# A change to a kernel

A Trainium2 kernel in raw Bass. Each change is traced through the code before it is run; then its result is given, and at the end why.

## The inputs

From the reference program:

~~~python
kernel_name = 'mk_conv_attn_hybrid_d2_conv_nhwc512_r2_d53e91'
~~~

The reference program's inputs, by name, type and shape:

~~~text
x: float32 [4, 32, 32, 256]
L0_conv_W_theta: float32 [256, 32]
L0_conv_b_theta: float32 [32]
L0_conv_W_phi: float32 [256, 32]
L0_conv_b_phi: float32 [32]
L0_conv_W_g: float32 [256, 32]
L0_conv_b_g: float32 [32]
L0_conv_W_out: float32 [32, 256]
L0_conv_b_out: float32 [256]
L1_attn_w_qkv: float32 [768, 256]
L1_attn_w_out: float32 [256, 256]
L1_attn_b_out: float32 [256]
L1_ffn_W_gate: float32 [256, 16]
L1_ffn_W1: float32 [16, 256, 512]
L1_ffn_W2: float32 [16, 512, 256]
~~~

## The kernel

This version passes the check below. Parts that the changes do not touch are left out, as marked.

~~~python
from contextlib import ExitStack
import concourse.bass as bass
from concourse import mybir
P = 128
ALU = mybir.AluOpType
ACT = mybir.ActivationFunctionType
AX = mybir.AxisListType
F32 = mybir.dt.float32
BF16 = mybir.dt.bfloat16
I32 = mybir.dt.int32
U32 = mybir.dt.uint32
HEADS = 8
PINV_ITERS = 6
EPS_LN = 1e-5
QUADS = 4
class Chain:
    def __init__(self, sem, per_pass=0):
        self.sem, self.per_pass, self.n = sem, per_pass, 0
    def link(self, eng, ins, i=None):
        self.n += 1
        ins.then_inc(self.sem, 1)
        eng.wait_ge(self.sem, self.n if i is None else i * self.per_pass + self.n)
    def close(self):
        assert self.n == self.per_pass, ("steps of a pass", self.n)
def conv_attn_nystrom_moe_kernel(
    nc, x, w_theta, b_theta, w_phi, b_phi, w_g, b_g, w_out0, b_out0, w_qkv, w_out1, b_out1, w_gate, w1, w2, out,
):
    B, HH, WW, D = x.shape
    N = HH * WW
    T = B * N
    NT = N // P
    TT = T // P
    KC = D // P
    F = w_theta.shape[1]
    HD = D // HEADS
    M = P
    RUN = N // M
    GH = P // HD
    NG = HEADS // GH
    E, _, H = w1.shape
    HC = H // P
    BLOCKS = 2 * T // P + E
    SLOT_ROWS = 2 * T
    HALF = N // 2
    assert F == HD == 32 and GH == NG * 2 == QUADS and HALF == 512 and NT == 8 and KC == 2
    x_rows = x.rearrange("b h w d -> (b h w) d")
    x_dram = x_rows.rearrange("(t p) d -> p t d", p=P)
    out_dram = out.rearrange("b h w d -> (b h w) d").rearrange("(t p) d -> p t d", p=P)
    xn2_dram = nc.dram_tensor("xn2_scratch", (T, D), F32, kind="Internal").ap()
    y_dram = nc.dram_tensor("y_scratch", (SLOT_ROWS, D), F32, kind="Internal").ap()
    with ExitStack() as ctx:
        def sb(name, shape, dt=F32):
            return ctx.enter_context(nc.sbuf_tensor(name, shape, dt))
        def sem(name):
            return ctx.enter_context(nc.semaphore(name))
        PS = ctx.enter_context(nc.psum_tensor("PS", [P, 8, 512], F32))
        ident = sb("ident", [P, P])
        stacked_ident = sb("stacked_ident", [P, HD])
        ones = sb("ones", [P, P])
        lower = sb("lower", [P, P])
        low = sb("low", [P, 5632])
        wT_qkv = low[:, 0:1536].rearrange("p (c n) -> p c n", c=KC)
        wT_out1 = low[:, 1536:2048].rearrange("p (c n) -> p c n", c=KC)
        w_tpg = low[:, 2048:2240].rearrange("p (c n) -> p c n", c=KC)
        xm = low[:, 2304:2560].rearrange("p (c m) -> p c m", c=KC)
        wo0_sb = low[:, 2560:2816]
        bias_col = sb("bias_col", [P, 1])
        bo0 = low[:, 2816:3072]
        bo1 = low[:, 3072:3328]
        wgate_sb = sb("wgate_sb", [P, KC, E])
        t2_all = sb("t2_all", [P, TT, D])
        logits = sb("logits", [P, TT, E])
        arena = sb("arena", [P, 32 * 1024])
        xs = arena[:, 0:2048].rearrange("p (t d) -> p t d", d=D)
        xb = arena[:, 2048:4096].rearrange("p (t d) -> p t d", d=D)
        x1 = arena[:, 4096:6144].rearrange("p (t d) -> p t d", d=D)
        xn = arena[:, 6144:8192].rearrange("p (t d) -> p t d", d=D)
        xT = arena[:, 8192:10240].rearrange("p (c n) -> p c n", c=KC)
        thT = arena[:, 10240:11264]
        phT = arena[:, 11264:12288]
        gT = arena[:, 12288:13312]
        Pm = arena[:, 13312:15360].rearrange("p (b n) -> p b n", b=2)
        PT = arena[:, 15360:17408].rearrange("p (b n) -> p b n", b=2)
        qT = arena[:, 17408:19456].rearrange("p (c n) -> p c n", c=KC)
# ... lines 85 to 88 left out
        RX = arena[:, 23552:25600].rearrange("p (g h r m) -> p g h r m", g=NG, h=GH, r=2)
        AT = arena[:, 26624:27648].rearrange("p (g n) -> p g n", g=NG)
# ... lines 91 to 98 left out
        OT = low[:, 4864:5376].rearrange("p (b n) -> p b n", b=2)
# ... lines 100 to 109 left out
        BW = BLOCKS + 4
# ... lines 111 to 123 left out
        gates = sb("gates", [P, TT, 2])
        prob_sum = sb("prob_sum", [P, 2, TT])
# ... lines 126 to 131 left out
        total = low[:, 0:512]
        run = low[:, 512:1024]
        ended = low[:, 0:BW * E].rearrange("p (n e) -> p n e", e=E)
        oh = low[:, 1024:1536].bitcast(BF16).rearrange("p (t k e) -> p t k e", k=2, e=E)
        both = low[:, 1536:1792].bitcast(BF16)
        weighed = low[:, 1536:2560].rearrange("p (t k e) -> p t k e", k=2, e=E)
        probs = low[:, 2560:3072].rearrange("p (t e) -> p t e", e=E)
        ST = 4
        hot_lo = low[:, 2560:3584].bitcast(BF16).rearrange("p (b j n) -> p b j n", b=2, j=2 * ST)
        hot_hi = low[:, 3584:4224].bitcast(BF16).rearrange("p (b j n) -> p b j n", b=2, j=2 * ST)
        hot_val = low[:, 4224:5504].bitcast(BF16).rearrange("p (b a j n) -> p b a j n", b=2, a=2, j=2 * ST)
        slot = sb("slot", [P, 4, BW])
        slot_i = sb("slot_i", [P, BW], I32)
        token_of = sb("token_of", [P, BW], I32)
        row_of = sb("row_of", [P, BW], I32)
        expert_of = sb("expert_of", [P, BW], I32)
        w1_sb = arena[:, 0:E * KC * H]
        w2_sb = arena[:, E * KC * H:E * (KC * H + HC * D)]
        gather_ix = sb("gather_ix", [P, 4], I32)
        scatter_ix = sb("scatter_ix", [P, 4], I32)
        xg = low[:, 0:1024].rearrange("p (b d) -> p b d", b=4)
        xgT = low[:, 1024:1536].rearrange("p (b c n) -> p b c n", b=2, c=KC)
        hb = low[:, 1536:2560].rearrange("p (b n) -> p b n", b=2)
        hT = low[:, 2560:3584].rearrange("p (b c n) -> p b c n", b=2, c=HC)
        y_sb = low[:, 3584:4608].rearrange("p (b d) -> p b d", b=4)
        y_in = arena[:, 0:2 * TT * D].rearrange("p (c t k d) -> p c t k d", c=8, k=2, d=D)
        consts_ready = sem("consts_ready")
        weights_loaded = sem("weights_loaded")
        raw_w_loaded = sem("raw_w_loaded")
        prep_mm = sem("prep_mm")
        prep_copied = sem("prep_copied")
        padded = sem("padded")
        pool_chain = Chain(sem("pool_chain"))
        dve_chain0 = Chain(sem("dve_chain0"))
        dve_steps = Chain(sem("dve_steps"), 45)
        dve_chain2 = Chain(sem("dve_chain2"))
        x_loaded = sem("x_loaded")
        xb_ready = sem("xb_ready")
# ... lines 170 to 208 left out
        xn2_stored = sem("xn2_stored")
# ... lines 210 to 220 left out
        gix = sem("gix")
        six = sem("six")
        xg_loaded = [sem(f"xg_loaded{u}") for u in range(4)]
        y_stored = [sem(f"y_stored{u}") for u in range(4)]
        xt_mm = sem("xt_mm")
        xgT_ready = sem("xgT_ready")
        h_mm = sem("h_mm")
        gelu_done = sem("gelu_done")
        ht_mm = sem("ht_mm")
        hT_ready = sem("hT_ready")
        y_mm = sem("y_mm")
        y_copied = sem("y_copied")
        y_back = [sem(f"y_back{c}") for c in range(8)]
        rows_ready = sem("rows_ready")
        out_stored = sem("out_stored")
        block = ctx.enter_context(nc.Block())
        pieces = [(p, g, None) for p in ("scores", "transpose", "norm 1", "norm inf", "start") for g in range(NG)]
        pieces += [(k, g, pair) for k in range(PINV_ITERS - 1) for g in range(NG) for pair in range(2)]
        pieces += [(PINV_ITERS - 1, g, None) for g in range(NG)]
        n_pieces = len(pieces)
        assert n_pieces == 4 * NT
        slot_pieces = {h: pieces[NG + 4 * h:NG + 4 * h + 4] for h in range(NT)}
        PIECE_BANK = {n + 1: (7, 1)[n] if n < NG else (1, 6)[n % 2] for n in range(n_pieces)}
        piece_no = {pg: n + 1 for n, pg in enumerate(pieces)}
        BULK = 24
        FIRST = 4
        UNIT_BANK = dict(enumerate([6, 7, 4, 5, 2, 3, 6, 7, 0, 1, 4, 5, 2, 3, 0, 1, 4, 5, 6, 7, 4, 5, 4, 5]))
        UNIT_BANK.update({-4: 4, -3: 5, -2: 6, -1: 7})
        UNIT_PREV = {6: 0, 7: 1, 10: 2, 11: 3, 12: 4, 13: 5, 14: 8, 15: 9, 20: 16, 21: 17, 22: 20, 23: 21}
# ... lines 250 to 252 left out
        UNITS = 3 * NT
        RAW = 13312
        def s_banks(u):
            return 4 if NT <= u < 2 * NT else (4, 6)[u % 2]
        passed = {e: sem(f"passed_{e}") for e in ("pool", "pe", "dve", "sp")}
        def apart(eng, name):
            eng.sem_inc(passed[name], 1)
        @block.gpsimd
        def _(pool):
# ... lines 262 to 279 left out
            def deviation(t, i):
                pool_steps.link(pool, pool.tensor_scalar(aggr[:, t, 2:3], aggr[:, t, 1:2], EPS_LN, None, ALU.add), i)
                return pool.tensor_tensor(aggr[:, t, 3:4], aggr[:, t, 2:3], minus_half[:], ALU.pow)
            def add_bias(j):
                pool.wait_ge(x_loaded, (j + 1) * 16)
                pool.tensor_tensor(xb, xs, bo0.unsqueeze(1).broadcast_to([P, NT, D]), ALU.add).then_inc(xb_ready, 1)
            add_bias(0)
            with pool.Fori(0, B) as i:
                for t in range(NT + 1):
                    if t < NT:
                        pool.wait_ge(x1_done, i * NT + t + 1)
                        apart(pool, "pool")
                        deviation(t, i).then_inc(dev_ready, 1)
                    if t >= 1:
                        pool.wait_ge(xn_ready, i * NT + t)
                        pool.tensor_tensor(x1[:, t - 1, :], x1[:, t - 1, :], bo1, ALU.add).then_inc(x1b_ready, 1)
                add_bias(i + 1)
                for t in range(NT):
                    pool.wait_ge(x2_done, i * NT + t + 1)
                    apart(pool, "pool")
                    deviation(t, i).then_inc(dev2_ready, 1)
                pool_steps.close()
                pool.wait_ge(xn2_ready, (i + 1) * NT)
                pool.dma_start(xn2_dram.rearrange("(b t p) d -> b p t d", p=P, t=NT)[i], xn).then_inc(xn2_stored, 16)
                pool.wait_ge(xn2_stored, (i + 1) * 16)
                pool.sem_inc(xn_free, 1)
            def gather(n, b):
                pool.tensor_copy(gather_ix[:, b:b + 1], token_of[:, bass.ds(n, 1)]).then_inc(gix, 1)
                pool.wait_ge(gix, n + 1)
                apart(pool, "pool")
                pool.indirect_dma_start(xg[:, b, :], None, xn2_dram,
                                        bass.IndirectOffsetOnAxis(ap=gather_ix[:, b:b + 1], axis=0)).then_inc(xg_loaded[b], 16)
            pool.wait_ge(tables_ready, 1)
            for n in range(3):
                gather(n, n)
            with pool.Fori(0, BLOCKS // 4) as i:
                for u in range(4):
                    pool.wait_ge(xt_mm, i * 4 + u + 1)
                    gather(i * 4 + u + 3, (u + 3) % 4)
                    pool.tensor_copy(scatter_ix[:, u:u + 1], row_of[:, bass.ds(i * 4 + u, 1)]).then_inc(six, 1)
                    pool.wait_ge(six, i * 4 + u + 1)
                    pool.wait_ge(y_copied, i * 4 + u + 3)
                    apart(pool, "pool")
                    pool.indirect_dma_start(y_dram, bass.IndirectOffsetOnAxis(ap=scatter_ix[:, u:u + 1], axis=0),
                                            y_sb[:, u, :], None, bounds_check=SLOT_ROWS - 1,
                                            oob_is_err=False).then_inc(y_stored[u], 16)
            for b in range(3):
                pool.wait_ge(xg_loaded[b], 16 * (BLOCKS // 4 + 1))
        @block.sync
        def _(sp):
            sp.wait_ge(padded, 1)
            c = lambda ap: ap.rearrange("(f o) -> f o", o=1)
            for dst, src in (
                *[(w_tpg[:, :, F * k:F * k + F], w.rearrange("(c p) f -> p c f", p=P)) for k, w in enumerate((w_theta, w_phi, w_g))],
                *[(bias_col[F * k:F * k + F, :], c(b)) for k, b in enumerate((b_theta, b_phi, b_g))],
# ... lines 335 to 337 left out
            ):
                sp.dma_start(dst, src).then_inc(weights_loaded, 16)
            sp.dma_start(arena[:, RAW:RAW + 6 * D].rearrange("p (r d) -> p r d", d=D),
                         w_qkv.rearrange("(r p) d -> p r d", p=P)).then_inc(raw_w_loaded, 16)
            sp.dma_start(arena[:, RAW + 6 * D:RAW + 8 * D].rearrange("p (r d) -> p r d", d=D),
                         w_out1.rearrange("(r p) d -> p r d", p=P)).then_inc(raw_w_loaded, 16)
            with sp.Fori(0, B) as i:
                sp.dma_start(xs, x_dram.rearrange("p (b t) d -> b p t d", t=NT)[i]).then_inc(x_loaded, 16)
                sp.wait_ge(x_loaded, (i + 1) * 16)
                sp.wait_ge(bulk_mm, i * BULK + FIRST)
                sp.wait_ge(xb_ready, i + 1)
                apart(sp, "sp")
            sp.sem_inc(x_loaded, 16)
            sp.wait_ge(sample_done, B)
            sp.wait_ge(xn2_stored, 16 * B)
            for e in range(E):
                sp.dma_start(w1_sb.rearrange("p (e c h) -> p e c h", e=E, c=KC)[:, e],
                             w1.rearrange("e (c p) h -> p e c h", p=P)[:, e]).then_inc(experts_loaded, 16)
                sp.dma_start(w2_sb.rearrange("p (e c d) -> p e c d", e=E, c=HC)[:, e],
                             w2.rearrange("e (c p) d -> p e c d", p=P)[:, e]).then_inc(experts_loaded, 16)
                sp.wait_ge(experts_loaded, 32 * (e + 1))
            for u in range(4):
                sp.wait_ge(y_stored[u], 16 * (BLOCKS // 4))
            for c in range(8):
                sp.dma_start(y_in[:, c], y_dram.rearrange("(c t p k) d -> c p t k d", c=8, t=4, k=2)[c]).then_inc(y_back[c], 16)
            for c in range(8):
                sp.wait_ge(rows_ready, c + 1)
                sp.dma_start(out_dram[:, 4 * c:4 * c + 4, :], t2_all[:, 4 * c:4 * c + 4, :]).then_inc(out_stored, 16)
            sp.wait_ge(out_stored, 16 * 8)
        def transposes(pe, dst_bank, srcs):
            for n, s in enumerate(srcs):
                mm = pe.transpose(PS[0:s.shape[1], dst_bank, n * P:n * P + s.shape[0]], s, ident[0:s.shape[0], 0:s.shape[0]])
            return mm
        @block.tensor
        def _(pe):
            pe.wait_ge(consts_ready, 1)
            pe.wait_ge(raw_w_loaded, 32)
            raw = arena[:, RAW:RAW + 8 * D].rearrange("p (r d) -> p r d", d=D)
            for n in range(4):
                srcs = [raw[:, r, c * P:(c + 1) * P] for r in (2 * n, 2 * n + 1) for c in range(KC)]
# ... lines 378 to 381 left out
            def bulk_free(n):
                if n in UNIT_PREV:
                    last = UNIT_PREV[n]
                    pe.wait_ge(bulk_act if last % 2 else bulk_dve, (act_count if last % 2 else dve_count)(i, last))
            def bulk_done(n):
                pe.wait_ge(bulk_dve, dve_count(i, n))
                pe.wait_ge(bulk_act, act_count(i, n))
            def turn(n, src, half):
                for c in range(KC):
                    bulk_free(n + c)
                    srcs = [src[:, 4 * half + t, c * P:(c + 1) * P] for t in range(4)]
                    transposes(pe, UNIT_BANK[n + c], srcs).then_inc(bulk_mm, 1)
            def project(bank, w, m, half, src):
                for c in range(KC):
                    mm = pe.matmul(PS[0:m, bank, :], w[c], src[:, c, half * 512:half * 512 + 512],
                                   start=c == 0, stop=c == KC - 1)
                return mm
            def project_tpg(half):
                project(6 + half, [w_tpg[:, c, :] for c in range(KC)], 3 * F, half, x0T).then_inc(tpg_mm, 1)
            def turn_g(j):
                pe.wait_ge(tpg_ready, j * 2 + 2)
                apart(pe, "pe")
                for t in range(NT):
                    mm = pe.transpose(PS[:, 0, t * F:(t + 1) * F], gT[0:F, t * P:(t + 1) * P], ident[0:F, 0:F])
                mm.then_inc(gt_mm, 1)
# ... lines 407 to 435 left out
            with pe.Fori(0, B) as i:
                def copied(u):
                    pe.wait_ge(t_act, i * UNITS + u + 1)
                    if u >= 2 * NT:
                        pe.wait_ge(t_dve, i * NT + u - 2 * NT + 1)
                def turn_probs(u, k):
                    if k == 0:
                        pe.wait_ge(s_exp, i * UNITS + u + 1)
                        if u >= 1:
                            copied(u - 1)
                    mm = transposes(pe, 2 + k, [Pm[:, u % 2, (4 * k + n) * P:(4 * k + n + 1) * P] for n in range(4)])
                    if k == 1:
                        mm.then_inc(t_mm, 1)
                def turn_inverses(t):
                    pe.wait_ge(inv_ready, i * NT + t + 1)
                    if t == 0:
                        pe.wait_ge(pr_used, i * UNITS + 2 * NT)
                    if t >= 2:
                        pe.wait_ge(ot_ready, i * UNITS + 2 * NT + t - 1)
                    for g in range(NG):
                        for j in range(QUADS):
                            h = g * GH + j
                            mm = pe.matmul(PS[HD * j:HD * j + HD, 0, g * P:(g + 1) * P], head_inv[:, t % 2, h:h + 1].broadcast_to([P, HD]),
                                           ident[:], start=True, stop=True, tile_position=(0, HD * j))
                    mm.then_inc(inv_mm, 1)
# ... lines 461 to 495 left out
                def qk(n, r, half):
                    bulk_free(n)
                    project(UNIT_BANK[n], [wT_qkv[:, c, r * P:(r + 1) * P] for c in range(KC)], P, half, xT).then_inc(bulk_mm, 1)
# ... lines 499 to 534 left out
                def value_rows(n):
                    bulk_free(n)
                    for t2 in range(2):
                        t = 2 * (n - 12) + t2
                        for c in range(KC):
                            mm = pe.matmul(PS[:, UNIT_BANK[n], t2 * D:(t2 + 1) * D], xT[:, c, t * P:(t + 1) * P],
                                           wT_qkv[:, c, 2 * D:3 * D], start=c == 0, stop=c == KC - 1)
                    mm.then_inc(bulk_mm, 1)
# ... lines 543 to 546 left out
                for g in range(NG):
                    pe.matmul(PS[:, PIECE_BANK[g + 1], :], q_lm[:, g, :], kl_bd[:, g, :], start=True, stop=True).then_inc(pinv_mm, 1)
                for k in range(2):
                    scores(NT, k)
# ... lines 551 to 595 left out
                def head_values(hs):
                    pe.wait_ge(pr_used, i * UNITS + NT + hs[-1] + 1)
                    for h in hs:
                        mm = pe.matmul(PS[:, 1, h * HD:(h + 1) * HD], RX[:, h // GH, h % GH, 1, :], W_sb[:, h, :],
                                       start=True, stop=True)
                    return mm
# ... lines 602 to 633 left out
                def gate(half):
                    for c in range(KC):
                        mm = pe.matmul(PS[0:E, 2 + half, :], wgate_sb[:, c, :], xT[:, c, half * 512:half * 512 + 512],
                                       start=c == 0, stop=c == KC - 1)
                    mm.then_inc(gate_mm, 1)
# ... lines 639 to 652 left out
            pe.matmul(PS[:, 0, :], lower_h[:], both, start=True, stop=True)
            pe.matmul(PS[:, 1, :], ones_h[:], both, start=True, stop=True).then_inc(rank_mm, 1)
            def place(s, b, first=False):
                pe.wait_ge(sel_ready, s + 1)
                pe.wait_ge(rows_scaled, s + 1)
                for j in range(2 * ST):
                    mm = pe.matmul(PS[:, 2, 0:2 * BLOCKS], hot_lo[:, b, j, :], hot_val[:, b, :, j, :],
                                   start=first and j == 0, stop=False, skip_group_check=True)
                mm.then_inc(sel_used, 1)
# ... lines 662 to 667 left out
            def turn_rows(b, r, p, m):
                pe.wait_ge(xg_loaded[b], 16 * (r + 1))
                transposes(pe, p, [xg[:, b, c * P:(c + 1) * P] for c in range(KC)]).then_inc(xt_mm, 1)
            def hidden(n, p, e):
                pe.wait_ge(xgT_ready, n + 1)
                pe.wait_ge(experts_loaded, e * 32 + 32)
                for c in range(KC):
                    mm = pe.matmul(PS[:, 2 + p, :], xgT[:, p, c, :], w1_sb[:, bass.ds(e * (KC * H) + c * H, H)],
                                   start=c == 0, stop=c == KC - 1)
                mm.then_inc(h_mm, 1)
# ... lines 678 to 682 left out
            with pe.Fori(0, BLOCKS // 4) as i:
                for u in range(4):
# ... lines 685 to 687 left out
                    pe.wait_ge(gelu_done, n + 1)
                    transposes(pe, 4 + p, [hb[:, p, c * P:(c + 1) * P] for c in range(HC)]).then_inc(ht_mm, 1)
                    hidden(n + 1, 1 - p, e_next)
                    turn_rows((u + 2) % 4, i + (u + 2) // 4, p, n + 2)
                    e = expert(n)
                    pe.wait_ge(hT_ready, n + 1)
                    pe.wait_ge(y_copied, n + 1)
                    for c in range(HC):
                        mm = pe.matmul(PS[:, 6 + p, 0:D], hT[:, p, c, :], w2_sb[:, bass.ds(e * (HC * D) + c * D, D)],
# ... lines 697 to 699 left out
        def _(act):
            act.wait_ge(weights_loaded, 16 * 13)
            i = 0
            def bulk(n, dst, scale=1.0):
                act.wait_ge(bulk_mm, mm_count(i, n))
                act.activation(dst, PS[:, UNIT_BANK[n], :], ACT.Identity, scale=scale).then_inc(bulk_act, 1)
            def tpg_out(j, half):
                act.wait_ge(tpg_mm, j * 2 + half + 1)
                for k, dst in enumerate((thT, phT, gT)):
                    rows = slice(F * k, F * k + F)
                    ins = act.activation(dst[0:F, half * 512:half * 512 + 512], PS[rows, 6 + half, :], ACT.Identity, bias=bias_col[rows, :])
                ins.then_inc(tpg_ready, 1)
            bulk(-3, x0T[:, 1, 0:512])
            bulk(-1, x0T[:, 1, 512:1024])
            for half in range(2):
                tpg_out(0, half)
            with act.Fori(0, B) as i:
                def exponentials(u):
# ... lines 718 to 726 left out
                    else:
                        for h in range(HEADS):
                            o = h * M
                            ins = act.activation(Pm[:, u % 2, o:o + M], src[:, o:o + M], ACT.Exp, bias=neg_max[:, u % 2, h:h + 1],
                                                 accum_out=head_sum[:, u % 2, h:h + 1])
                        ins.then_inc(s_exp, 1)
                def turned(u):
                    act.wait_ge(t_mm, i * UNITS + u + 1)
                    if u >= 2:
                        act.wait_ge(pv_mm, i * UNITS + u - 1)
                    if u < 2 * NT:
                        act.copy(PT[:, u % 2, :], PS[:, 2:4, :].rearrange("p b n -> p (b n)")).then_inc(t_act, 1)
                    else:
                        act.copy(PT[:, u % 2, 0:512], PS[:, 2, :]).then_inc(t_act, 1)
# ... lines 741 to 774 left out
            act.activation(probs, probs, ACT.Exp)
            act.activation(gates[:], gates[:], ACT.Exp).then_inc(probs_exp, 1)
            def scale_rows(s, b, again):
                act.wait_ge(hi_ready, s + 1)
                if again:
                    act.wait_ge(sel_used, s - 1)
                for k in range(2):
                    ins = act.activation(hot_val[:, b, 0, k::2, :], hot_hi[:, b, k::2, :], ACT.Copy, scale=row_no[:, k:k + 1])
                ins.then_inc(rows_scaled, 1)
            for b in range(2):
                scale_rows(b, b, False)
# ... lines 786 to 788 left out
            act.wait_ge(h_mm, 1)
            act.activation(hb[:, 0, :], PS[:, 2, :], ACT.Gelu).then_inc(gelu_done, 1)
            with act.Fori(0, BLOCKS // 4) as i:
                for u in range(4):
                    n = i * 4 + u
                    act.wait_ge(h_mm, n + 2)
                    act.wait_ge(ht_mm, n + 1)
                    act.activation(hb[:, 1 - u % 2, :], PS[:, 3 - u % 2, :], ACT.Gelu).then_inc(gelu_done, 1)
        @block.vector
        def _(dve):
# ... lines 799 to 820 left out
            i = 0
            def bulk(n, dst, scale=None):
                dve.wait_ge(bulk_mm, mm_count(i, n))
                src = PS[:, UNIT_BANK[n], :]
                if scale is not None:
                    cp = dve.tensor_scalar(dst, src, scale, None, ALU.mult)
                else:
                    cp = dve.tensor_copy(dst, src)
                cp.then_inc(bulk_dve, 1)
            def maxima(u, pass_no=None):
                dve.wait_ge(s_mm, (i if pass_no is None else pass_no) * UNITS + u + 1)
                if u >= 2:
                    dve.wait_ge(s_exp, i * UNITS + u - 1)
                src = PS[:, s_banks(u):s_banks(u) + 2, :].rearrange("p b n -> p (b n)")
                dst = neg_max[:, u % 2, 0:1]
                if u >= 2 * NT:
                    src, dst = src.rearrange("p (h m) -> p h m", m=M), neg_max[:, u % 2, :]
                dve.tensor_reduce(dst, src, AX.X, ALU.max, negate=True).then_inc(s_max, 1)
            def g_out(j):
                dve.wait_ge(gt_mm, j + 1)
                dve.tensor_copy(misc[:, 0, :], PS[:, 0, 0:NT * F]).then_inc(g_ready, 1)
# ... lines 842 to 845 left out
            with dve.Fori(0, B) as i:
                link = lambda ins: dve_steps.link(dve, ins, i)
                def inverses(t):
                    u = 2 * NT + t
                    dve.wait_ge(s_exp, i * UNITS + u + 1)
                    if t >= 2:
                        dve.wait_ge(inv_mm, i * NT + t - 1)
                    dve.reciprocal(head_inv[:, t % 2, :], head_sum[:, u % 2, :]).then_inc(inv_ready, 1)
                def turned(t):
                    u = 2 * NT + t
                    dve.wait_ge(t_mm, i * UNITS + u + 1)
                    dve.wait_ge(pv_mm, i * UNITS + u - 1)
                    dve.tensor_copy(PT[:, u % 2, 512:1024], PS[:, 3, :]).then_inc(t_dve, 1)
                def out_t(u):
                    dve.wait_ge(pv_mm, i * UNITS + u + 1)
                    if u >= 2:
                        dve.wait_ge(pr_mm, i * UNITS + u - 1)
                    if u < 2 * NT:
                        dve.tensor_copy(OT[:, u % 2, 0:P], PS[:, 0, 0:P]).then_inc(ot_ready, 1)
                    else:
                        dve.wait_ge(inv_copied, i * NT + u - 2 * NT + 1)
                        dve.tensor_tensor(OT[:, u % 2, :], PS[:, 0, 256:512], inv_T[:, u % 2, :], ALU.mult).then_inc(ot_ready, 1)
                def moments(row, t, done):
                    link(dve.bn_stats(stats[:, 0:6], row))
                    apart(dve, "dve")
                    dve.bn_aggr(aggr[:, t, 0:2], stats[:, 0:6]).then_inc(done, 1)
                def norm(row, t):
                    return dve.tensor_scalar(xn[:, t, :], row, aggr[:, t, 0:1], aggr[:, t, 3:4], ALU.subtract, ALU.mult)
                def t2_row(t):
                    return t2_all[:, bass.ds(i * NT + t, 1), :].rearrange("p o d -> p (o d)")
                def norm0(t):
                    dve.wait_ge(dev_ready, i * NT + t + 1)
                    norm(x1[:, t, :], t).then_inc(xn_ready, 1)
                def norm1(t):
                    dve.wait_ge(dev2_ready, i * NT + t + 1)
                    norm(t2_row(t), t).then_inc(xn2_ready, 1)
                def rows0(t):
                    u = t
                    link(dve.reciprocal(row_inv[:, t:t + 1], row_sum[:, t:t + 1]))
                    dve.wait_ge(pr_mm, i * UNITS + u + 1)
                    dve.scalar_tensor_tensor(x1[:, t, :], PS[:, 1, 0:D], row_inv[:, t:t + 1], xb[:, t, :],
                                             ALU.mult, ALU.add).then_inc(pr_used, 1)
                    dve.wait_ge(pr_used, i * UNITS + u + 1)
                    moments(x1[:, t, :], t, x1_done)
                def rows1(t):
                    u = 2 * NT + t
                    dve.wait_ge(pr_mm, i * UNITS + u + 1)
                    dve.wait_ge(x1b_ready, i * NT + t + 1)
                    dve.tensor_tensor(t2_row(t), PS[:, 1, 0:D], x1[:, t, :], ALU.add).then_inc(pr_used, 1)
                    dve.wait_ge(pr_used, i * UNITS + u + 1)
                    apart(dve, "dve")
                    moments(t2_row(t), t, x2_done)
# ... lines 898 to 919 left out
                for c in range(KC):
                    ins = dve.tensor_reduce(xm[:, c, :], xT[:, c, :].rearrange("p (m r) -> p m r", r=RUN), AX.X, ALU.add)
                ins.then_inc(xm_ready, 1)
                bulk(8, qT[:, 0, 512:1024], scale=HD ** -0.5)
                bulk(10, kT[:, 0, 512:1024])
                dve.wait_ge(lm_mm, i + 1)
                for j in range(GH):
# ... lines 927 to 929 left out
                    dve.tensor_scalar(kl_bd[rows, :, j * M:(j + 1) * M], sums[:, 1], 1.0 / RUN, None, ALU.mult)
                dve.tensor_scalar(q_lm.rearrange("p g m -> p (g m)"), PS[:, 6, 0:NG * M], HD ** -0.5 / RUN, None, ALU.mult).then_inc(lm_ready, 1)
                scale_c = small[:, 8:16]
                heads = lambda ap: ap.rearrange("p (h m) -> p h m", m=M)
                spread = lambda ap: ap.unsqueeze(2).broadcast_to([P, GH, M])
                for g in range(NG):
                    bank = heads(PS[:, PIECE_BANK[g + 1], :])
                    dve.wait_ge(pinv_mm, i * n_pieces + g + 1)
                    link(dve.tensor_reduce(small[:, 16 + 4 * g:20 + 4 * g], bank, AX.X, ALU.max, negate=True))
                    dve.tensor_tensor(RX[:, g, :, 1, :], bank, spread(small[:, 16 + 4 * g:20 + 4 * g]), ALU.add).then_inc(pinv_in, 1)
                bulk(12, v[:, 0:2, :].rearrange("p t d -> p (t d)"))
                maxima(NT)
                for g in range(NG):
                    dve.wait_ge(pinv_exp, i * NG + g + 1)
                    link(dve.tensor_reduce(small[:, 56 + 4 * g:60 + 4 * g], RX[:, g, :, 1, :], AX.X, ALU.add))
                    link(dve.reciprocal(small[:, 24:28], small[:, 56 + 4 * g:60 + 4 * g]))
                    dve.tensor_tensor(RX[:, g, :, 1, :], RX[:, g, :, 1, :], spread(small[:, 24:28]), ALU.mult).then_inc(pinv_ev, 1)
                    if g == 0:
                        bulk(14, v[:, 4:6, :].rearrange("p t d -> p (t d)"))
                def inverse_piece(p, g, pair):
                    k = piece_no[(p, g, pair)]
                    dve.wait_ge(pinv_mm, i * n_pieces + k)
                    done = lambda ins: ins.then_inc(pinv_ev, 1)
                    A, bank = RX[:, g, :, 1, :], PS[:, PIECE_BANK[k], :]
                    if p == "transpose":
# ... lines 955 to 974 left out
                for s in range(NT + 2):
# ... lines 976 to 978 left out
                    if s >= 2:
                        h = s - 2
                        link(dve.reciprocal(row_inv[:, h:h + 1], row_sum[:, h:h + 1]))
                        dve.wait_ge(pr_mm, i * UNITS + NT + h + 1)
                        dve.tensor_scalar(W_sb[:, h, :], PS[:, 0, 256:256 + HD], row_inv[:, h:h + 1], None, ALU.mult).then_inc(pr_used, 1)
                    mine = slot_pieces.get(s, [])
                    for piece in mine[0:1]:
# ... lines 986 to 994 left out
                for s in range(NT + 2):
# ... lines 996 to 999 left out
                    if s == 0:
                        dve.wait_ge(y_head_mm, i + 1)
                        dve.tensor_tensor(Y_sb, PS[:, 1, 0:D].rearrange("p (h d) -> p h d", d=HD),
                                          scale_c.unsqueeze(2).broadcast_to([P, HEADS, HD]), ALU.mult).then_inc(y_head_ready, 1)
                    if s + 1 < NT:
                        inverses(s + 1)
# ... lines 1006 to 1033 left out
            dve.tensor_tensor(gates[:], top[:, :, 0:2], spread(top[:, :, 0], 2), ALU.subtract)
            dve.tensor_tensor(probs, logits[:], spread(top[:, :, 0], E), ALU.subtract).then_inc(probs_in, 1)
            for t in range(TT):
                ins = dve.max_index(out=top_i[:, t, :], in_max=top[:, t, :], in_values=logits[:, t, :])
            link(ins)
            link(dve.tensor_copy(pick[:], top_i[:, :, 0:2]))
            link(dve.tensor_tensor(oh.rearrange("p t k e -> p (t k) e"), iota_e[:].unsqueeze(1).broadcast_to([P, 2 * TT, E]),
                                   spread(pick[:].rearrange("p t k -> p (t k)"), E), ALU.is_equal))
            by_t = lambda ap: ap.rearrange("p (t e) -> p t e", e=E)
            dve.tensor_tensor(by_t(both), oh[:, :, 0, :], oh[:, :, 1, :], ALU.add).then_inc(hot_ready, 1)
            dve.wait_ge(probs_exp, 1)
            link(dve.tensor_reduce(prob_sum[:, 0, :], probs, AX.X, ALU.add))
            link(dve.reciprocal(prob_sum[:, 1, :], prob_sum[:, 0, :]))
            dve.tensor_tensor(gates[:], gates[:], spread(prob_sum[:, 1, :], 2), ALU.mult)
            dve.wait_ge(rank_mm, 1)
            by_e = lambda ap: ap.rearrange("p (e t) -> p e t", e=E)
            counts = PS[:, 1, :].rearrange("p (t e) -> p e t", e=E)
            link(dve.tensor_copy(by_e(total), counts))
            link(dve.tensor_tensor_scan(run, total, zero_col[:].broadcast_to([P, TT * E]), 0.0, ALU.add, ALU.add))
            link(dve.tensor_tensor(total, run, total, ALU.subtract))
            first, last = by_e(total)[:, :, 0], by_e(run)[:, :, TT - 1]
            link(dve.tensor_tensor(col_e[:, 0, :], last, first, ALU.subtract))
            link(dve.tensor_scalar(col_ei[:], col_e[:, 0, :], float(P - 1), None, ALU.add))
            link(dve.tensor_scalar(col_ei[:], col_ei[:], 7, 7, ALU.logical_shift_right, ALU.logical_shift_left))
            link(dve.tensor_copy(col_e[:, 1, :], col_ei[:]))
# ... lines 1059 to 1069 left out
            link(dve.tensor_copy(pos_hi[:], pos_i[:, 2]))
            def select(s, b, again):
                mine = bass.ds(s * (2 * ST), 2 * ST)
                row_of_all = lambda ap, n: ap[:].unsqueeze(1).broadcast_to([P, 2 * ST, n])
                if again:
                    dve.wait_ge(rows_scaled, s - 1)
                    dve.wait_ge(sel_used, s - 1)
                dve.tensor_tensor(hot_hi[:, b], row_of_all(iota_hi, BLOCKS), spread(pos_hi[:, mine], BLOCKS),
                                  ALU.is_equal).then_inc(hi_ready, 1)
                dve.tensor_tensor(hot_lo[:, b], row_of_all(iota_lo, P), spread(pos_lo[:, mine], P), ALU.is_equal)
                dve.wait_ge(hi_ready, s + 1)
                dve.tensor_tensor(hot_val[:, b, 1], hot_hi[:, b], spread(tile_no[:].rearrange("p t k -> p (t k)")[:, mine], BLOCKS),
                                  ALU.mult).then_inc(sel_ready, 1)
            for b in range(2):
                select(b, b, False)
            with dve.Fori(1, TT // ST // 2) as i:
                for b in range(2):
                    select(2 * i + b, b, True)
            link(dve.tensor_tensor(ended, spread(iota_blk[:], E), col_e[:, 2, :].unsqueeze(1).broadcast_to([P, BW, E]), ALU.is_ge))
            dve.memset(slot[:, 0, :], 0.0)
            link(dve.tensor_reduce(slot[:, 2, :], ended, AX.X, ALU.add))
            dve.tensor_scalar(expert_of[:], slot[:, 2, :], float(E - 1), None, ALU.min)
            dve.wait_ge(sel_used, TT // ST)
            link(dve.tensor_copy(slot[:, 1, 0:BLOCKS], PS[:, 2, 0:BLOCKS]))
            link(dve.scalar_tensor_tensor(slot[:, 0, 0:BLOCKS], PS[:, 2, BLOCKS:2 * BLOCKS], 256.0, slot[:, 1, 0:BLOCKS], ALU.mult, ALU.add))
            dve.tensor_scalar(slot_i[:], slot[:, 0, :], -1.0, 0.0, ALU.add, ALU.max)
            link(dve.tensor_scalar(slot[:, 1, :], slot[:, 0, :], 0.0, float(4 * SLOT_ROWS), ALU.is_equal, ALU.mult))
            dve.scalar_tensor_tensor(row_of[:], slot[:, 0, :], -1.0, slot[:, 1, :], ALU.add, ALU.add)
            link(dve.tensor_scalar(token_of[:], slot_i[:], 1, None, ALU.logical_shift_right))
            for u in range(2):
                dve.memset(small[:, 44 + u:45 + u], 0.0).then_inc(y_copied, 1)
            dve.memset(small[:, 46:47], 0.0).then_inc(tables_ready, 1)
            def rows_turned(n, p):
                dve.wait_ge(xt_mm, n + 1)
                dve.tensor_copy(xgT[:, p].rearrange("p c n -> p (c n)"), PS[:, p, 0:D]).then_inc(xgT_ready, 1)
            rows_turned(0, 0)
            rows_turned(1, 1)
            def expert_copies(i, u, again):
                n, p = i * 4 + u, u % 2
                dve.wait_ge(ht_mm, n + 2)
                dve.tensor_copy(hT[:, p].rearrange("p c n -> p (c n)"), PS[:, 4 + p, :]).then_inc(hT_ready, 1)
                dve.wait_ge(h_mm, n + 1)
                rows_turned(n + 2, p)
                dve.wait_ge(y_mm, n + 1)
                if again:
                    dve.wait_ge(y_stored[u], i * 16)
                dve.tensor_copy(y_sb[:, u, :], PS[:, 6 + p, 0:D]).then_inc(y_copied, 1)
            for u in range(4):
                expert_copies(0, u, False)
            with dve.Fori(1, BLOCKS // 4) as i:
                for u in range(4):
                    expert_copies(i, u, True)
            for c in range(8):
                dve.wait_ge(y_back[c], 16)
                for k in range(2):
                    for t in range(4):
                        tt = 4 * c + t
                        ins = dve.scalar_tensor_tensor(t2_all[:, tt, :], y_in[:, c, t, k, :], gates[:, tt, k:k + 1], t2_all[:, tt, :],
                                                       ALU.mult, ALU.add)
                    if k == 0:
                        link(ins)
                ins.then_inc(rows_ready, 1)
_INS = ['x', 'L0_conv_W_theta', 'L0_conv_b_theta', 'L0_conv_W_phi', 'L0_conv_b_phi', 'L0_conv_W_g', 'L0_conv_b_g',
        'L0_conv_W_out', 'L0_conv_b_out', 'L1_attn_w_qkv', 'L1_attn_w_out', 'L1_attn_b_out', 'L1_ffn_W_gate',
        'L1_ffn_W1', 'L1_ffn_W2']
_OUTS = [((4, 32, 32, 256), 'float32')]
def kernel(**inputs):
    import numpy as _np
    import concourse.bacc as _bacc
    from concourse import mybir as _mybir
    from concourse.bass_utils import run_bass_kernel_spmd as _run
    nc = _bacc.Bacc("TRN2", target_bir_lowering=False, num_devices=1)
    arrays, args = {}, []
    for name in _INS:
        a = _np.ascontiguousarray(inputs[name])
        arrays[f"in_{name}_dram"] = a
        args.append(nc.dram_tensor(f"in_{name}_dram", a.shape, _mybir.dt.from_np(a.dtype), kind="ExternalInput").ap())
    for i, (shape, dtype) in enumerate(_OUTS):
        dt = _mybir.dt.from_np(_np.dtype(dtype))
        args.append(nc.dram_tensor(f"out_{i}_dram", shape, dt, kind="ExternalOutput").ap())
# ... lines 1150 to 1153 left out
~~~

## The check

Each version is built for the chip and then run in the instruction-level simulator with its race detector on. The run must end, and the outputs must be finite and agree with the reference within bounds. A version can fail by a data race, a semaphore race, a deadlock, NaN or inf, wrong values, a read of memory that it has not written, or a refusal by the build. The simulator fills memory that was never written with NaN and refuses most reads of bytes that still belong to an earlier tile.

## Change 1, to the kernel above

~~~diff
--- before.py
+++ after.py
@@ -22,6 +22,7 @@
         eng.wait_ge(self.sem, self.n if i is None else i * self.per_pass + self.n)
     def close(self):
         assert self.n == self.per_pass, ("steps of a pass", self.n)
+        self.n = 0
 def conv_attn_nystrom_moe_kernel(
     nc, x, w_theta, b_theta, w_phi, b_phi, w_g, b_g, w_out0, b_out0, w_qkv, w_out1, b_out1, w_gate, w1, w2, out,
 ):
@@ -40,14 +41,13 @@
     E, _, H = w1.shape
     HC = H // P
     BLOCKS = 2 * T // P + E
-    SLOT_ROWS = 2 * T
+    NO_ROW = 4 * T
     HALF = N // 2
     assert F == HD == 32 and GH == NG * 2 == QUADS and HALF == 512 and NT == 8 and KC == 2
     x_rows = x.rearrange("b h w d -> (b h w) d")
     x_dram = x_rows.rearrange("(t p) d -> p t d", p=P)
-    out_dram = out.rearrange("b h w d -> (b h w) d").rearrange("(t p) d -> p t d", p=P)
-    xn2_dram = nc.dram_tensor("xn2_scratch", (T, D), F32, kind="Internal").ap()
-    y_dram = nc.dram_tensor("y_scratch", (SLOT_ROWS, D), F32, kind="Internal").ap()
+    out_rows = out.rearrange("b h w d -> (b h w) d")
+    rows_dram = nc.dram_tensor("rows_scratch", (T, D + 2), F32, kind="Internal").ap()
     with ExitStack() as ctx:
         def sb(name, shape, dt=F32):
             return ctx.enter_context(nc.sbuf_tensor(name, shape, dt))
@@ -68,7 +68,7 @@
         bo0 = low[:, 2816:3072]
         bo1 = low[:, 3072:3328]
         wgate_sb = sb("wgate_sb", [P, KC, E])
-        t2_all = sb("t2_all", [P, TT, D])
+        t2 = sb("t2", [P, NT, D])
         logits = sb("logits", [P, TT, E])
         arena = sb("arena", [P, 32 * 1024])
         xs = arena[:, 0:2048].rearrange("p (t d) -> p t d", d=D)
@@ -142,6 +142,7 @@
         hot_val = low[:, 4224:5504].bitcast(BF16).rearrange("p (b a j n) -> p b a j n", b=2, a=2, j=2 * ST)
         slot = sb("slot", [P, 4, BW])
         slot_i = sb("slot_i", [P, BW], I32)
+        pick_i = sb("pick_i", [P, BW], I32)
         token_of = sb("token_of", [P, BW], I32)
         row_of = sb("row_of", [P, BW], I32)
         expert_of = sb("expert_of", [P, BW], I32)
@@ -149,12 +150,14 @@
         w2_sb = arena[:, E * KC * H:E * (KC * H + HC * D)]
         gather_ix = sb("gather_ix", [P, 4], I32)
         scatter_ix = sb("scatter_ix", [P, 4], I32)
-        xg = low[:, 0:1024].rearrange("p (b d) -> p b d", b=4)
-        xgT = low[:, 1024:1536].rearrange("p (b c n) -> p b c n", b=2, c=KC)
-        hb = low[:, 1536:2560].rearrange("p (b n) -> p b n", b=2)
-        hT = low[:, 2560:3584].rearrange("p (b c n) -> p b c n", b=2, c=HC)
-        y_sb = low[:, 3584:4608].rearrange("p (b d) -> p b d", b=4)
-        y_in = arena[:, 0:2 * TT * D].rearrange("p (c t k d) -> p c t k d", c=8, k=2, d=D)
+        xg = low[:, 0:4 * (D + 2)].rearrange("p (b d) -> p b d", b=4)
+        xgT = low[:, 1040:1552].rearrange("p (b c n) -> p b c n", b=2, c=KC)
+        hb = low[:, 1552:2576].rearrange("p (b n) -> p b n", b=2)
+        hT = low[:, 2576:3600].rearrange("p (b c n) -> p b c n", b=2, c=HC)
+        y_sb = low[:, 3600:4624].rearrange("p (b d) -> p b d", b=4)
+        pick_of = sb("pick_of", [P, BW, 2])
+        gate_parts = sb("gate_parts", [P, 4, 2])
+        slot_gate = sb("slot_gate", [P, 4])
         consts_ready = sem("consts_ready")
         weights_loaded = sem("weights_loaded")
         raw_w_loaded = sem("raw_w_loaded")
@@ -230,8 +233,9 @@
         hT_ready = sem("hT_ready")
         y_mm = sem("y_mm")
         y_copied = sem("y_copied")
-        y_back = [sem(f"y_back{c}") for c in range(8)]
-        rows_ready = sem("rows_ready")
+        gate_chain = Chain(sem("gate_chain"), 8)
+        gates_made = sem("gates_made")
+        gates_stored = sem("gates_stored")
         out_stored = sem("out_stored")
         block = ctx.enter_context(nc.Block())
         pieces = [(p, g, None) for p in ("scores", "transpose", "norm 1", "norm inf", "start") for g in range(NG)]
@@ -300,29 +304,41 @@
                     deviation(t, i).then_inc(dev2_ready, 1)
                 pool_steps.close()
                 pool.wait_ge(xn2_ready, (i + 1) * NT)
-                pool.dma_start(xn2_dram.rearrange("(b t p) d -> b p t d", p=P, t=NT)[i], xn).then_inc(xn2_stored, 16)
+                of_sample = lambda rows: rows.rearrange("(b t p) d -> b p t d", p=P, t=NT)[i]
+                pool.dma_start(of_sample(rows_dram)[:, :, 0:D], xn).then_inc(xn2_stored, 16)
+                pool.dma_start(of_sample(out_rows), t2[:]).then_inc(out_stored, 16)
                 pool.wait_ge(xn2_stored, (i + 1) * 16)
+                pool.wait_ge(out_stored, (i + 1) * 16)
                 pool.sem_inc(xn_free, 1)
             def gather(n, b):
                 pool.tensor_copy(gather_ix[:, b:b + 1], token_of[:, bass.ds(n, 1)]).then_inc(gix, 1)
                 pool.wait_ge(gix, n + 1)
                 apart(pool, "pool")
-                pool.indirect_dma_start(xg[:, b, :], None, xn2_dram,
+                pool.indirect_dma_start(xg[:, b, :], None, rows_dram,
                                         bass.IndirectOffsetOnAxis(ap=gather_ix[:, b:b + 1], axis=0)).then_inc(xg_loaded[b], 16)
+            def add_rows(i, u, again):
+                pool.wait_ge(xt_mm, i * 4 + u + 1)
+                gather(i * 4 + u + 3, (u + 3) % 4)
+                pool.tensor_copy(scatter_ix[:, u:u + 1], row_of[:, bass.ds(i * 4 + u, 1)]).then_inc(six, 1)
+                pool.wait_ge(six, i * 4 + u + 1)
+                pool.wait_ge(y_copied, i * 4 + u + 3)
+                if u >= 1:
+                    pool.wait_ge(y_stored[u - 1], (i + 1) * 16)
+                elif again:
+                    pool.wait_ge(y_stored[3], i * 16)
+                apart(pool, "pool")
+                pool.indirect_dma_start(out_rows, bass.IndirectOffsetOnAxis(ap=scatter_ix[:, u:u + 1], axis=0),
+                                        y_sb[:, u, :], None, bounds_check=T - 1, oob_is_err=False,
+                                        compute_op=ALU.add).then_inc(y_stored[u], 16)
             pool.wait_ge(tables_ready, 1)
+            pool.wait_ge(gates_stored, 16)
             for n in range(3):
                 gather(n, n)
-            with pool.Fori(0, BLOCKS // 4) as i:
+            for u in range(4):
+                add_rows(0, u, False)
+            with pool.Fori(1, BLOCKS // 4) as i:
                 for u in range(4):
-                    pool.wait_ge(xt_mm, i * 4 + u + 1)
-                    gather(i * 4 + u + 3, (u + 3) % 4)
-                    pool.tensor_copy(scatter_ix[:, u:u + 1], row_of[:, bass.ds(i * 4 + u, 1)]).then_inc(six, 1)
-                    pool.wait_ge(six, i * 4 + u + 1)
-                    pool.wait_ge(y_copied, i * 4 + u + 3)
-                    apart(pool, "pool")
-                    pool.indirect_dma_start(y_dram, bass.IndirectOffsetOnAxis(ap=scatter_ix[:, u:u + 1], axis=0),
-                                            y_sb[:, u, :], None, bounds_check=SLOT_ROWS - 1,
-                                            oob_is_err=False).then_inc(y_stored[u], 16)
+                    add_rows(i, u, True)
             for b in range(3):
                 pool.wait_ge(xg_loaded[b], 16 * (BLOCKS // 4 + 1))
         @block.sync
@@ -350,6 +366,8 @@
             sp.sem_inc(x_loaded, 16)
             sp.wait_ge(sample_done, B)
             sp.wait_ge(xn2_stored, 16 * B)
+            sp.wait_ge(gates_made, 1)
+            sp.dma_start(rows_dram.rearrange("(t p) d -> p t d", p=P)[:, :, D:D + 2], gates[:]).then_inc(gates_stored, 16)
             for e in range(E):
                 sp.dma_start(w1_sb.rearrange("p (e c h) -> p e c h", e=E, c=KC)[:, e],
                              w1.rearrange("e (c p) h -> p e c h", p=P)[:, e]).then_inc(experts_loaded, 16)
@@ -358,12 +376,6 @@
                 sp.wait_ge(experts_loaded, 32 * (e + 1))
             for u in range(4):
                 sp.wait_ge(y_stored[u], 16 * (BLOCKS // 4))
-            for c in range(8):
-                sp.dma_start(y_in[:, c], y_dram.rearrange("(c t p k) d -> c p t k d", c=8, t=4, k=2)[c]).then_inc(y_back[c], 16)
-            for c in range(8):
-                sp.wait_ge(rows_ready, c + 1)
-                sp.dma_start(out_dram[:, 4 * c:4 * c + 4, :], t2_all[:, 4 * c:4 * c + 4, :]).then_inc(out_stored, 16)
-            sp.wait_ge(out_stored, 16 * 8)
         def transposes(pe, dst_bank, srcs):
             for n, s in enumerate(srcs):
                 mm = pe.transpose(PS[0:s.shape[1], dst_bank, n * P:n * P + s.shape[0]], s, ident[0:s.shape[0], 0:s.shape[0]])
@@ -872,7 +884,7 @@
                 def norm(row, t):
                     return dve.tensor_scalar(xn[:, t, :], row, aggr[:, t, 0:1], aggr[:, t, 3:4], ALU.subtract, ALU.mult)
                 def t2_row(t):
-                    return t2_all[:, bass.ds(i * NT + t, 1), :].rearrange("p o d -> p (o d)")
+                    return t2[:, t, :]
                 def norm0(t):
                     dve.wait_ge(dev_ready, i * NT + t + 1)
                     norm(x1[:, t, :], t).then_inc(xn_ready, 1)
@@ -1044,7 +1056,7 @@
             dve.wait_ge(probs_exp, 1)
             link(dve.tensor_reduce(prob_sum[:, 0, :], probs, AX.X, ALU.add))
             link(dve.reciprocal(prob_sum[:, 1, :], prob_sum[:, 0, :]))
-            dve.tensor_tensor(gates[:], gates[:], spread(prob_sum[:, 1, :], 2), ALU.mult)
+            dve.tensor_tensor(gates[:], gates[:], spread(prob_sum[:, 1, :], 2), ALU.mult).then_inc(gates_made, 1)
             dve.wait_ge(rank_mm, 1)
             by_e = lambda ap: ap.rearrange("p (e t) -> p e t", e=E)
             counts = PS[:, 1, :].rearrange("p (t e) -> p e t", e=E)
@@ -1093,42 +1105,41 @@
             link(dve.tensor_copy(slot[:, 1, 0:BLOCKS], PS[:, 2, 0:BLOCKS]))
             link(dve.scalar_tensor_tensor(slot[:, 0, 0:BLOCKS], PS[:, 2, BLOCKS:2 * BLOCKS], 256.0, slot[:, 1, 0:BLOCKS], ALU.mult, ALU.add))
             dve.tensor_scalar(slot_i[:], slot[:, 0, :], -1.0, 0.0, ALU.add, ALU.max)
-            link(dve.tensor_scalar(slot[:, 1, :], slot[:, 0, :], 0.0, float(4 * SLOT_ROWS), ALU.is_equal, ALU.mult))
-            dve.scalar_tensor_tensor(row_of[:], slot[:, 0, :], -1.0, slot[:, 1, :], ALU.add, ALU.add)
+            link(dve.tensor_scalar(slot[:, 1, :], slot[:, 0, :], 0.0, float(NO_ROW), ALU.is_equal, ALU.mult))
+            dve.tensor_scalar(pick_i[:], slot_i[:], 1, None, ALU.bitwise_and)
             link(dve.tensor_scalar(token_of[:], slot_i[:], 1, None, ALU.logical_shift_right))
+            link(dve.tensor_copy(slot[:, 3, :], token_of[:]))
+            dve.tensor_tensor(row_of[:], slot[:, 3, :], slot[:, 1, :], ALU.add)
+            link(dve.tensor_copy(pick_of[:, :, 1], pick_i[:]))
+            link(dve.tensor_scalar(pick_of[:, :, 0], pick_of[:, :, 1], -1.0, 1.0, ALU.mult, ALU.add))
             for u in range(2):
                 dve.memset(small[:, 44 + u:45 + u], 0.0).then_inc(y_copied, 1)
             dve.memset(small[:, 46:47], 0.0).then_inc(tables_ready, 1)
-            def rows_turned(n, p):
+            def rows_turned(n, p, u, chain):
                 dve.wait_ge(xt_mm, n + 1)
+                chain(dve.tensor_tensor(gate_parts[:, u, :], xg[:, u, D:D + 2],
+                                        pick_of[:, bass.ds(n, 1), :].rearrange("p o k -> p (o k)"), ALU.mult))
+                chain(dve.tensor_tensor(slot_gate[:, u:u + 1], gate_parts[:, u, 0:1], gate_parts[:, u, 1:2], ALU.add))
                 dve.tensor_copy(xgT[:, p].rearrange("p c n -> p (c n)"), PS[:, p, 0:D]).then_inc(xgT_ready, 1)
-            rows_turned(0, 0)
-            rows_turned(1, 1)
+            rows_turned(0, 0, 0, link)
+            rows_turned(1, 1, 1, link)
             def expert_copies(i, u, again):
                 n, p = i * 4 + u, u % 2
                 dve.wait_ge(ht_mm, n + 2)
                 dve.tensor_copy(hT[:, p].rearrange("p c n -> p (c n)"), PS[:, 4 + p, :]).then_inc(hT_ready, 1)
                 dve.wait_ge(h_mm, n + 1)
-                rows_turned(n + 2, p)
+                rows_turned(n + 2, p, (u + 2) % 4, lambda ins: gate_chain.link(dve, ins, i))
                 dve.wait_ge(y_mm, n + 1)
                 if again:
                     dve.wait_ge(y_stored[u], i * 16)
-                dve.tensor_copy(y_sb[:, u, :], PS[:, 6 + p, 0:D]).then_inc(y_copied, 1)
+                dve.tensor_scalar(y_sb[:, u, :], PS[:, 6 + p, 0:D], slot_gate[:, u:u + 1], None, ALU.mult).then_inc(y_copied, 1)
             for u in range(4):
                 expert_copies(0, u, False)
+            gate_chain.close()
             with dve.Fori(1, BLOCKS // 4) as i:
                 for u in range(4):
                     expert_copies(i, u, True)
-            for c in range(8):
-                dve.wait_ge(y_back[c], 16)
-                for k in range(2):
-                    for t in range(4):
-                        tt = 4 * c + t
-                        ins = dve.scalar_tensor_tensor(t2_all[:, tt, :], y_in[:, c, t, k, :], gates[:, tt, k:k + 1], t2_all[:, tt, :],
-                                                       ALU.mult, ALU.add)
-                    if k == 0:
-                        link(ins)
-                ins.then_inc(rows_ready, 1)
+                gate_chain.close()
 _INS = ['x', 'L0_conv_W_theta', 'L0_conv_b_theta', 'L0_conv_W_phi', 'L0_conv_b_phi', 'L0_conv_W_g', 'L0_conv_b_g',
         'L0_conv_W_out', 'L0_conv_b_out', 'L1_attn_w_qkv', 'L1_attn_w_out', 'L1_attn_b_out', 'L1_ffn_W_gate',
         'L1_ffn_W1', 'L1_ffn_W2']
~~~

### Trace

1. Hunks in order.
- `Chain.close` now sets `self.n = 0`.
- `SLOT_ROWS` becomes `NO_ROW = 4 * T`; `xn2_dram` and `y_dram` become `rows_dram` (T, D+2); `out_dram` becomes `out_rows`.
- `t2_all` [P, TT, D] becomes `t2` [P, NT, D], one sample.
- `pick_i`, `pick_of`, `gate_parts`, `slot_gate` are new; `xg` widens to 258 columns, so `xgT`, `hb`, `hT`, `y_sb` shift by 16 words in `low`; `y_in` goes.
- Semaphores: `y_back` and `rows_ready` go; `gate_chain` (8 per pass), `gates_made`, `gates_stored` arrive.
- Pool stores xn and t2 per sample, gathers from `rows_dram`, and scatters with `compute_op=ALU.add` into `out_rows`, first pass peeled.
- SP stores `gates` to columns D:D+2; its final read-back and stores go.
- DVE: `gates_made`, new table lines, gate selection in `rows_turned`, scaled `y_sb`; the final combine goes.

2. Sizes. `total` spans 512 = TT*E words, and T = 4096, TT = 32, so E = 16. BLOCKS = 64 + 16 = 80, BW = 84, 20 passes of four blocks. SBUF shrinks: t2 saves 24 KiB per partition against under 2 KiB of additions.

3. `t2` reuse. Could DVE overwrite row t in sample i+1 while Pool's store of sample i reads it? Pool waits `xn2_ready` at (i+1)*8, issues both stores, waits `xn2_stored` and `out_stored` at (i+1)*16, then does `pool.sem_inc(xn_free, 1)`. The wait on `xn_free` is in lines left out. DVE is the writer of xn in `norm`, and `rows1` consumes attention results that follow from that sample's `norm0`. The unchanged guard for xn therefore lies upstream of the t2 write, and its increment now covers both stores. In the other direction, `norm1` reads a row after waiting on `pr_used`, so all eight rows are complete at the store.

4. `rows_dram` contents. xn goes to columns 0:256 at row b*1024+t*128+p; gates go to 256:258 via `"(t p) d -> p t d"`, the same row number. SP waits `gates_made`, incremented by the multiply that finishes `gates`, and no printed line rewrites `gates`. Pool has waited `xn2_stored` itself and adds `pool.wait_ge(gates_stored, 16)` before gather 0. Every gathered byte is written and ordered. The store puts 4096 two-element runs over 16 engines, 256 each, under the 65,535 limit.

5. Is there a cycle, since SP waits for `gates_made` before loading experts? That increment needs `probs_exp` from ACT and the router work, none of which uses experts; on PE `hidden` alone waits `experts_loaded`. No cycle is visible.

6. `low` overlaps. xg 0:1032, xgT 1040:1552, hb 1552:2576, hT 2576:3600, y_sb 3600:4624, all disjoint and under 5632. hb now touches hot_lo at 2560:2576. ACT writes hb after `h_mm`, which needs xgT, which needs a gather, which needs `tables_ready`; DVE signals that after `dve.wait_ge(sel_used, TT // ST)`. The xgT tail at 1536:1552 covers `both`, whose PE reader ended before DVE's `rank_mm` wait. `ended` is read by a linked reduction before `tables_ready`.

7. Tables. `slot_i` is written unlinked, then `slot[:, 1, :]` is linked, so the later increment on DVE's strict FIFO also covers `slot_i`. `pick_i` reads it, `token_of` links, `slot[:, 3, :]` copies token and links, `row_of` adds. The `pick_of` column 1 copy comes after links that cover `pick_i`, and column 0 reads column 1 after its link. For value s = slot-1, token = s>>1 and pick = s&1, matching the old `(c t p k)` row order. An empty slot gives 0 + 16384, above `bounds_check=T - 1` = 4095, so its row is skipped. Columns 80..83 come from the memset 0: token 0, pick 0, finite. The int32 and with immediate 1 has the form of the existing shift on int32.

8. `gate_chain`. Each `rows_turned` links twice, four per pass: n runs 1..8. Pass 0 waits 1..8, then close asserts 8 and resets. The loop body is traced once with i from 1: waits 9..16 at i = 1, 81..88 at i = 10, 153..160 at i = 19. Each matches the increments. Without the reset the second close would assert at 16. The two prologue calls use the `link` of the table lines.

9. Could the gather into `xg[:, b]` overtake DVE's new read of columns D:D+2? `gather(n+3)` overwrites block n-1's buffer and waits only `xt_mm` ≥ n+1, which speaks for PE. Trip n = 1: gather 4 hits buffer 0 with `xt_mm` ≥ 2, possibly both prologue transposes, so that wait alone would leave DVE's read of block 0 open. But Pool has already passed `add_rows(0, 0)`, whose `y_copied` ≥ 3 counts two memsets plus block 0's scaled copy; that copy follows `rows_turned(0..2)` on DVE. Generally `add_rows` n-1 waited `y_copied` ≥ n+2, placing DVE past block n+1's gate read. The last gather, 82, replaces 78 under the same rule. In the forward direction, DVE waits `xt_mm` n+1, and PE waited `xg_loaded` before that transpose.

10. `slot_gate` column u: block n+2 writes column (u+2)%4 while block n reads u. Column reuse is four blocks apart, with chained DVE waits between. n+2 reaches 81 within `pick_of`'s 84; column (3+2)%4 = 1 agrees with buffer 81%4 = 1.

11. Accumulating scatter. The DMA page of the Trainium skill warns that an accumulate loses another write landing between its read and write, and that indices must be unique within one DMA. Within one block all rows belong to one expert, and a token's two picks are distinct experts, so valid tokens are unique. Between blocks: u ≥ 1 waits `y_stored[u - 1]` at (i+1)*16; u = 0 waits `y_stored[3]` at i*16. At i = 1, u = 0 that is 16, block 3 done; at i = 19 it is 304, block 75 done... corrected: block 4*18+3 = 75, the immediate predecessor of 76. The base rows were landed by Pool's `out_stored` waits. Accumulate from Pool is the permitted SWDGE form, and f32 to f32 needs no cast.

12. Does the scatter wait hang anything? It depends on Pool's own earlier DMA. DVE's wait on `y_stored[u]` at i*16 concerns block n-4, and Pool's `y_copied` need is for the current block, whose gather was issued three trips before. Gathers precede these waits inside `add_rows`, so PE is fed. The trip proceeds.

13. Removed waits. SP's last waits are `y_stored[u]` ≥ 320 = 16*20 for each u, covering all 80 scatters, hence the output is complete. `scatter_ix` column reuse: Pool has waited for store n-2 before rewriting n-4's column.

14. Operands: `tensor_scalar` takes one PSUM tensor and a [P,1] SBUF scalar; the gate products use SBUF inputs starting at partition 0. The value is t2 + Σ gate·y, with only the addition order changed.

15. Weighing. The riskiest new access is DVE's read of gathered gate columns against the next gather, closed by `pool.wait_ge(y_copied, i * 4 + u + 3)` one trip earlier; next is the accumulate, closed by the `y_stored[u - 1]` wait. The residue is the unseen `xn_free` wait and the builder's handling of `compute_op`. A pass is forecast.

Verdict before the run: it passes the check (chance of passing: 84 in 100).

### Result

The version passed the check.

## Why change 1 passed

A near version produced NaN or inf:

~~~text
NonfiniteError: y_scratch has 262144 nan elements, 100%
~~~

From that version to this one (the hunks that bear on the fault; 10 others are left out):

~~~diff
--- before.py
+++ after.py
@@ -41,12 +42,11 @@
     HC = H // P
     BLOCKS = 2 * T // P + E
-    SLOT_ROWS = 2 * T
+    NO_ROW = 4 * T
     HALF = N // 2
     assert F == HD == 32 and GH == NG * 2 == QUADS and HALF == 512 and NT == 8 and KC == 2
     x_rows = x.rearrange("b h w d -> (b h w) d")
     x_dram = x_rows.rearrange("(t p) d -> p t d", p=P)
-    out_dram = out.rearrange("b h w d -> (b h w) d").rearrange("(t p) d -> p t d", p=P)
-    xn2_dram = nc.dram_tensor("xn2_scratch", (T, D), F32, kind="Internal").ap()
-    y_dram = nc.dram_tensor("y_scratch", (SLOT_ROWS, D), F32, kind="Internal").ap()
+    out_rows = out.rearrange("b h w d -> (b h w) d")
+    rows_dram = nc.dram_tensor("rows_scratch", (T, D + 2), F32, kind="Internal").ap()
     with ExitStack() as ctx:
         def sb(name, shape, dt=F32):
@@ -301,6 +305,9 @@
                 pool_steps.close()
                 pool.wait_ge(xn2_ready, (i + 1) * NT)
-                pool.dma_start(xn2_dram.rearrange("(b t p) d -> b p t d", p=P, t=NT)[i], xn).then_inc(xn2_stored, 16)
+                of_sample = lambda rows: rows.rearrange("(b t p) d -> b p t d", p=P, t=NT)[i]
+                pool.dma_start(of_sample(rows_dram)[:, :, 0:D], xn).then_inc(xn2_stored, 16)
+                pool.dma_start(of_sample(out_rows), t2[:]).then_inc(out_stored, 16)
                 pool.wait_ge(xn2_stored, (i + 1) * 16)
+                pool.wait_ge(out_stored, (i + 1) * 16)
                 pool.sem_inc(xn_free, 1)
             def gather(n, b):
@@ -308,20 +315,29 @@
                 pool.wait_ge(gix, n + 1)
                 apart(pool, "pool")
-                pool.indirect_dma_start(xg[:, b, :], None, xn2_dram,
+                pool.indirect_dma_start(xg[:, b, :], None, rows_dram,
                                         bass.IndirectOffsetOnAxis(ap=gather_ix[:, b:b + 1], axis=0)).then_inc(xg_loaded[b], 16)
+            def add_rows(i, u, again):
+                pool.wait_ge(xt_mm, i * 4 + u + 1)
+                gather(i * 4 + u + 3, (u + 3) % 4)
+                pool.tensor_copy(scatter_ix[:, u:u + 1], row_of[:, bass.ds(i * 4 + u, 1)]).then_inc(six, 1)
+                pool.wait_ge(six, i * 4 + u + 1)
+                pool.wait_ge(y_copied, i * 4 + u + 3)
+                if u >= 1:
+                    pool.wait_ge(y_stored[u - 1], (i + 1) * 16)
+                elif again:
+                    pool.wait_ge(y_stored[3], i * 16)
+                apart(pool, "pool")
+                pool.indirect_dma_start(out_rows, bass.IndirectOffsetOnAxis(ap=scatter_ix[:, u:u + 1], axis=0),
+                                        y_sb[:, u, :], None, bounds_check=T - 1, oob_is_err=False,
+                                        compute_op=ALU.add).then_inc(y_stored[u], 16)
             pool.wait_ge(tables_ready, 1)
+            pool.wait_ge(gates_stored, 16)
             for n in range(3):
                 gather(n, n)
-            with pool.Fori(0, BLOCKS // 4) as i:
+            for u in range(4):
+                add_rows(0, u, False)
+            with pool.Fori(1, BLOCKS // 4) as i:
                 for u in range(4):
-                    pool.wait_ge(xt_mm, i * 4 + u + 1)
-                    gather(i * 4 + u + 3, (u + 3) % 4)
-                    pool.tensor_copy(scatter_ix[:, u:u + 1], row_of[:, bass.ds(i * 4 + u, 1)]).then_inc(six, 1)
-                    pool.wait_ge(six, i * 4 + u + 1)
-                    pool.wait_ge(y_copied, i * 4 + u + 3)
-                    apart(pool, "pool")
-                    pool.indirect_dma_start(y_dram, bass.IndirectOffsetOnAxis(ap=scatter_ix[:, u:u + 1], axis=0),
-                                            y_sb[:, u, :], None, bounds_check=SLOT_ROWS - 1, compute_op=ALU.add,
-                                            oob_is_err=False).then_inc(y_stored[u], 16)
+                    add_rows(i, u, True)
             for b in range(3):
                 pool.wait_ge(xg_loaded[b], 16 * (BLOCKS // 4 + 1))
@@ -359,10 +377,4 @@
             for u in range(4):
                 sp.wait_ge(y_stored[u], 16 * (BLOCKS // 4))
-            for c in range(8):
-                sp.dma_start(y_in[:, c], y_dram.rearrange("(c t p k) d -> c p t k d", c=8, t=4, k=2)[c]).then_inc(y_back[c], 16)
-            for c in range(8):
-                sp.wait_ge(rows_ready, c + 1)
-                sp.dma_start(out_dram[:, 4 * c:4 * c + 4, :], t2_all[:, 4 * c:4 * c + 4, :]).then_inc(out_stored, 16)
-            sp.wait_ge(out_stored, 16 * 8)
         def transposes(pe, dst_bank, srcs):
             for n, s in enumerate(srcs):
~~~

The riskiest place is the base of the accumulating scatter. With `compute_op=ALU.add` the DMA reads its destination and writes back the sum (the Trainium skill says so of accumulating DMAs), so every row added to must first hold data.

Here the target is `out_rows`. `pool.dma_start(of_sample(out_rows), t2[:])` stores the residual rows of each sample, and `pool.wait_ge(out_stored, (i + 1) * 16)` lands them before the expert loop on the same queue. The `y_stored[u - 1]` and `y_stored[3]` waits then keep the accumulates one at a time.

The near version put the same `compute_op=ALU.add` on `y_dram`, an Internal scratch that no printed line fills. The simulator starts it as NaN, and NaN plus a value stays NaN. The message names `y_scratch` with 262144 elements, 100%. The tensor holds 8192 × 256 = 2097152, and one eighth is 262144, so the check likely fired at one of SP's eight read-backs, `y_dram.rearrange(...)[c]`.

In the earlier passing kernel that scatter had no `compute_op`: it overwrote, so the scratch's first contents did not matter. What the near version would give on a chip was not run.

The trace in hindsight. The forecast was right. Step 11 decided it: "The base rows were landed by Pool's `out_stored` waits" is the protection that the near version lacked, though step 15 ranked the gather into `xg` first and named only the `y_stored[u - 1]` wait for the accumulate.

Recounted: `gate_chain` reaches 160 at i = 19, `y_stored` 304 covers block 75, SP's final 320 is 16 × 20, and the last gather, 82, replaces block 78.

Step 3 rested on the left-out wait for `xn_free`, and step 15 left the builder's handling of `compute_op` open; the pass settles both for the checker.

To carry over. When a scatter DMA gains an accumulate operation, find the write that fills every destination row it adds to and the wait that lands that write first; then check that successive accumulates into shared rows wait for each other.
